# A change to a kernel

A Trainium2 kernel in raw Bass. Each change is traced through the code before it is run; then its result is given, and at the end why.

## The inputs

From the reference program:

~~~python
kernel_name = 'mk_conv_seq_d2_conv_nchw256_cc1be4'
~~~

The reference program's inputs, by name, type and shape:

~~~text
x: float32 [32, 256, 32, 32]
L0_conv_Wg: float32 [128, 256]
L0_conv_bg: float32 [128]
L0_conv_Wth: float32 [128, 256]
L0_conv_bth: float32 [128]
L0_conv_Wph: float32 [128, 256]
L0_conv_bph: float32 [128]
L0_conv_Ww: float32 [256, 128]
L0_conv_bw: float32 [256]
L0_conv_gamma: float32 [256]
L0_conv_beta: float32 [256]
L1_conv_weights: float32 [256, 256, 3, 3]
L1_conv_gamma: float32 [256]
L1_conv_beta: float32 [256]
~~~

## The kernel

This version passes the check below. Parts that the changes do not touch are left out, as marked.

~~~python
from contextlib import ExitStack
import concourse.bass as bass
from concourse import mybir
fp32 = mybir.dt.float32
fp16 = mybir.dt.float16
bf16 = mybir.dt.bfloat16
fp8 = mybir.dt.float8e4
u8 = mybir.dt.uint8
i16 = mybir.dt.int16
ALU = mybir.AluOpType
ACT = mybir.ActivationFunctionType
AX = mybir.AxisListType
P = 128
B, C, H, W = 32, 256, 32, 32
IC = C // 2
N = H * W
KT = C // P
HALF = 512
NH = N // HALF
NT = N // P
NQ = 4
QW = N // NQ
RH = H // NH
HP, WP = H + 2, W + 2
TAPS = 9
WJ = W // 2
PLANES = 4
PLANE_ORDER = (1, 2, 0, 3)
# ... lines 29 to 34 stand in the diff
W_S, TH_S, PH_S, G_S, Y_S, WW_S = 2.0**10, 2.0**6, 2.0**6, 2.0**6, 2.0**8, 2.0**9
TH_F = TH_S / W_S
G_F = G_S / W_S
SCORE_F = 1.0 / (TH_S * PH_S)
Y_F = Y_S / G_S
WY_F = 1.0 / (Y_S * WW_S)
def wait_count(eng, sem, value):
    if isinstance(value, int) and value <= 0:
        return
    eng.wait_ge(sem, value)
def wait_alone(eng, sem, value):
    wait_count(eng, sem, value)
    if not isinstance(value, int):
        eng.sem_inc(carrier[eng.engine], 1)
carrier = {}
def pairs(eng, first, last, emit, peel_front, peel_back, unroll=2):
    for b in range(first, first + peel_front):
        emit(b, b % unroll, b // unroll)
    lo, hi = first + peel_front, last + 1 - peel_back
    assert (hi - lo) % unroll == 0
    if hi > lo:
        with eng.Fori(0, (hi - lo) // unroll) as turn:
            for u in range(unroll):
                b = lo + u
                emit(turn * unroll + b, b % unroll, turn + b // unroll)
    for b in range(hi, last + 1):
        emit(b, b % unroll, b // unroll)
def build(nc, x, wgT, wthT, wphT, wwT, bg, bth, bph, bw, gamma0, beta0, w_cin, w_cout, gamma1, beta1, out):
    with ExitStack() as ctx:
        ctx.enter_context(nc.allow_non_contiguous_dma(reason="columns of parameters"))
        def sb(name, shape, dt, stack=ctx):
            return stack.enter_context(nc.sbuf_tensor(name, shape, dt))
        def sem(name):
            return ctx.enter_context(nc.semaphore(name))
        y_dram = nc.dram_tensor("y_scratch", [B, P, 2, N], fp16, kind="Internal").ap()
        z_dram = nc.dram_tensor("z_scratch", [B, KT, P, N], fp32, kind="Internal").ap()
# ... lines 71 to 73 left out
        wproj = sb("wproj", [P, 3, KT, 2, IC], fp16)
        ww16 = sb("ww16", [P, 2, C], fp16)
        wu = sb("wu", [P, KT, 3, PLANES, C], fp8)
        b_ic = sb("b_ic", [P, 3], fp32)
        b_ics = sb("b_ics", [P, 3], fp32)
        ch0 = sb("ch0", [P, 3, KT], fp32)
        ch1 = sb("ch1", [P, 2, KT], fp32)
# ... lines 81 to 87 stand in the diff
        a0 = sb("a0", [P, KT], fp32)
        c0 = sb("c0", [P, KT], fp32)
# ... lines 90 to 100 stand in the diff
        x32 = sb("x32", [P, 2, KT, N], fp32, pa)
        x16 = sb("x16", [P, 2, 2, KT, N], fp16, pa)
        t32 = sb("t32", [P, 2, HALF], fp32, pa)
        tp16 = sb("tp16", [P, 2, 2, 2, N], fp16, pa)
        g16 = sb("g16", [P, 2, 2, NT, IC], fp16, pa)
        negmax = sb("negmax", [P, 2], fp32, pa)
        shift = sb("shift", [P, 2], fp32, pa)
# ... lines 108 to 113 stand in the diff
        p16_lo = p16[:, :, 1].bitcast(bf16)
        pT_part = (pT[:, 0:NT], pT[:, NT:2 * NT].bitcast(bf16))
        def x_part(par, a, c, cols):
# ... lines 117 to 126 stand in the diff
        tout = zb.ap().rearrange("p a k n -> p (a k) n")
        psum = ctx.enter_context(nc.psum_tensor("psum", [P, 8, HALF], fp32))
        S = [psum[:, 0:2, :], psum[:, 2:4, :]]
        YB = [psum[:, 4, 0:QW], psum[:, 5, 0:QW]]
        M = [psum[:, 6, :], psum[:, 7, :]]
        w_loaded, b_loaded, wc_loaded = sem("w_loaded"), sem("b_loaded"), sem("wc_loaded")
        whi_ready, wlo_ready, bias_ready, conv_w_ready, alpha_ready = (
            sem("whi_ready"), sem("wlo_ready"), sem("bias_ready"), sem("conv_w_ready"), sem("alpha_ready"))
        x_loaded, xh_ready, xl_ready = [sem(f"x_loaded{i}") for i in range(2)], sem("xh_ready"), sem("xl_ready")
        x_first, warm_ready = sem("x_first"), sem("warm_ready")
        g_done, gh_ready, gl_ready = sem("g_done"), sem("gh_ready"), sem("gl_ready")
        tp_done, t32_ready, tph_ready, tpl_ready = sem("tp_done"), sem("t32_ready"), sem("tph_ready"), sem("tpl_ready")
        s_done, max_ready, shift_ready, exp_done = sem("s_done"), sem("max_ready"), sem("shift_ready"), sem("exp_done")
        recip_ready, phi_ready, plo_ready = (
            sem("recip_ready"), sem("p_hi_ready"), sem("p_lo_ready"))
# ... lines 142 to 148 stand in the diff
        xb_loaded = [sem(f"xb_loaded{i}") for i in range(2)]
        yb_loaded = [sem(f"yb_loaded{i}") for i in range(2)]
        z_stored = [sem(f"z_stored{i}") for i in range(2)]
        v_stored = [sem(f"v_stored{i}") for i in range(2)]
        z_kept, v_dve, v_pool = sem("z_kept"), sem("v_dve"), sem("v_pool")
        wyb_done, z_ready, sign_ready = sem("wyb_done"), sem("z_ready"), sem("sign_ready")
        conv_done = [sem(f"conv_done{o}") for o in range(KT)]
        conv_stats = [sem(f"conv_stats{o}") for o in range(KT)]
        m_copied = [sem(f"m_copied{o}") for o in range(KT)]
        uv_ready = [sem(f"uv_ready{o}") for o in range(KT)]
# ... lines 159 to 164 stand in the diff
            carrier[e.engine] = sem(f"waited_{e.engine.name}")
        block = ctx.enter_context(nc.Block())
        def phase_a(eng, emit):
            pairs(eng, -2, B, emit, peel_front=4, peel_back=5)
        def in_batch(b, low=0, high=B - 1):
            return not isinstance(b, int) or low <= b <= high
        Y_EVAC = {0: (-1, 1), 2: (-1, 2), 4: (-1, 3), 6: (0, 0)}
        Y_RUN = {0: (-1, 2), 2: (-1, 3), 4: (0, 0), 6: (0, 1)}
        X_SPLIT = {3: (0, 0), 5: (0, 1), 7: (0, 2), 0: (-1, 3)}
        X_SPLIT_LO = {4: (0, 0), 6: (0, 1), 0: (-1, 2), 1: (-1, 3)}
        def wcols(part, parts):
            return slice(part * TAPS * C // parts, (part + 1) * TAPS * C // parts)
        def transform(eng, plane, par):
            d = [img[:, par, :, 1:1 + H, k:k + W - 1:2] for k in range(4)]
            left, right, op = ((d[0], d[2], ALU.subtract), (d[1], d[2], ALU.add),
                               (d[2], d[1], ALU.subtract), (d[1], d[3], ALU.subtract))[plane]
# ... lines 181 to 193 stand in the diff
            eng.dma_start(x32[:, 0, 0], x_v[0, :, 0]).then_inc(x_first, 16)
            eng.dma_start(x32[:, 0, 1], x_v[0, :, 1]).then_inc(x_loaded[0], 16)
            for i, w in enumerate((wthT, wphT, wgT)):
                eng.dma_start(wst[:, i], w.rearrange("(k p) i -> p k i", p=P)).then_inc(w_loaded, 16)
            eng.dma_start(wwst[:, :], wwT).then_inc(w_loaded, 16)
            for i, v in enumerate((bth, bph, bg)):
                eng.dma_start(b_ic[:, i:i + 1], v.rearrange("(p a) -> p a", a=1)).then_inc(b_loaded, 16)
            for i, v in enumerate((bw, gamma0, beta0)):
                eng.dma_start(ch0[:, i], v.rearrange("(k p) -> p k", p=P)).then_inc(b_loaded, 16)
            for i, v in enumerate((gamma1, beta1)):
                eng.dma_start(ch1[:, i], v.rearrange("(k p) -> p k", p=P)).then_inc(b_loaded, 16)
# ... lines 205 to 207 left out
            def load_y(b, par):
                eng.dma_start(yb[:, par], y_dram[b]).then_inc(yb_loaded[par], 16)
            def turn(b, par, _):
                for t in range(NT):
                    bt, nt = (b, t - 1) if t else (b - 1, NT - 1)
                    if in_batch(bt):
                        wait_alone(eng, plo_ready, NT * bt + nt + 1)
                        wait_alone(eng, y_done, NQ * (bt - 1) + nt // 2 + 1)
                        eng.dma_start_transpose(
                            pT[:, :, nt * P:(nt + 1) * P],
                            p16[:, nt % RING].rearrange("p a n -> p (a n)")).then_inc(pT_ready[nt], 16)
# ... lines 219 to 224 stand in the diff
                    if isinstance(b, int) and (b, t) == (-1, 3):
                        eng.dma_start(wconv[:, :, :], w_cin.rearrange("(k p) n -> p k n", p=P)).then_inc(wc_loaded, 16)
                    if isinstance(b, int) and b == B - 4 and t >= 4:
                        k, cols = (t - 4) // 2, wcols((t - 4) % 2, 2)
                        eng.wait_ge(conv_w_ready, 4)
                        eng.dma_start(wconv[:, k, cols], w_cout[k * P:(k + 1) * P, cols]).then_inc(wcout_loaded, 16)
                    if isinstance(b, int) and b in (B - 3, B - 2) and t == 2:
# ... lines 232 to 237 left out
            def turn_b1(b, par, n):
# ... lines 239 to 249 left out
                if in_batch(b - 1, 0, B - 3):
                    wait_alone(eng, v_dve, 2 * b)
                    wait_alone(eng, v_pool, 2 * b)
                    eng.dma_start(v_dram[b - 1], v8[:, 1 - par].rearrange("p a k h w -> p (a k h w)").bitcast(u8)).then_inc(
# ... lines 254 to 259 left out
            def load_z(b, r, half):
                eng.dma_start(zin[:, r], z_dram[b, half]).then_inc(z_loaded[r], 16)
            def load_v(b, par):
                eng.dma_start(v8[:, par].rearrange("p a k h w -> p (a k h w)").bitcast(u8), v_dram[b]).then_inc(
                    v_loaded[par], 16)
            for half in range(KT):
                first = half * B
# ... lines 267 to 291 stand in the diff
                    k = NT * b + t
                    if t >= 4 and in_batch(b + 1):
                        j = t - 4
                        eng.wait_ge(tph_ready, 4 * (b + 1) + j + 1)
                        cols = slice((j % 2) * HALF, (j % 2 + 1) * HALF)
                        eng.tensor_tensor(tp16[:, 1 - par, j // 2, 1, cols], t32[:, j % 2],
                                          tp16[:, 1 - par, j // 2, 0, cols], ALU.subtract).then_inc(tpl_ready, 1)
                    if in_batch(b):
                        eng.wait_ge(max_ready, k + 1)
                        wait_alone(eng, exp_done, k - 1)
                        eng.tensor_scalar(shift[:, t % 2:t % 2 + 1], negmax[:, t % 2:t % 2 + 1],
                                          SCORE_F, None, ALU.mult).then_inc(shift_ready, 1)
                    if t in X_SPLIT_LO and in_batch(b + 2 + X_SPLIT_LO[t][0]):
                        db, c = X_SPLIT_LO[t]
                        xp, cols = (par + db) % 2, slice((c % 2) * HALF, (c % 2 + 1) * HALF)
                        if isinstance(b, int) and b + 2 + db == 0 and c % 2:
                            continue
                        eng.wait_ge(xh_ready, 4 * (b + 2 + db) + c + 1)
                        eng.tensor_tensor(x_part(xp, 1, c // 2, cols), x32[:, xp, c // 2, cols],
                                          x_part(xp, 0, c // 2, cols), ALU.subtract).then_inc(xl_ready, 1)
                    if t - 1 in Y_EVAC and in_batch(b + Y_EVAC[t - 1][0]):
                        db, q = Y_EVAC[t - 1]
                        yp, cols = (par + db) % 2, slice(q * QW, (q + 1) * QW)
                        eng.wait_ge(yh_ready, NQ * (b + db) + q + 1)
# ... lines 316 to 322 stand in the diff
            for row in (0, HP - 1):
                eng.memset(v8[:, :, :, :, row, :].rearrange("p r a k w -> p (r a k) w"), 0.0).then_inc(border_ready, 1)
            def sums(half, i):
                eng.wait_ge(m_copied[half], 2 * i + 2)
                wait_count(eng, s_ready[half], 2 * i)
                eng.tensor_tensor(mm[:, 2], mm[:, 0], mm[:, 1], ALU.add).then_inc(uv_ready[half], 1)
                eng.tensor_tensor(mm[:, 3], mm[:, 0], mm[:, 1], ALU.subtract).then_inc(
                    uv_ready[half], 1)
            def turn_b1(b, par, n):
                if in_batch(b - 1):
                    wait_count(eng, v_stored[1 - par], 16 * (n - 1 + par))
                    wait_count(eng, conv_done[0], PLANES * (b - 2))
# ... lines 335 to 342 left out
        def _(eng):
            eng.wait_ge(warm_ready, 1)
            eng.activation(warm[:, 1:2], warm[:, 0:1], ACT.Exp)
            def turn(b, par, n):
                for t in range(NT):
                    k = NT * b + t
                    bt, nt = (b, t - 1) if t else (b - 1, NT - 1)
                    if isinstance(b, int) and (b, t) == (-1, 1):
# ... lines 351 to 354 left out
                        eng.activation(ww16[:, 0], wwst[:, :], ACT.Copy, scale=WW_S).then_inc(whi_ready, 1)
                    if 1 <= t <= 2 and in_batch(b):
                        eng.wait_ge(g_done, 2 * b + t)
                        wait_count(eng, y_done, NQ * (b - 1))
                        eng.activation(g16[:, par, 0, 4 * t - 4:4 * t].rearrange("p a i -> p (a i)"), M[t - 1], ACT.Copy,
                                       scale=G_F).then_inc(gh_ready, 1)
                    if 3 <= t <= 6 and in_batch(b + 1):
                        j = t - 3
                        if isinstance(b, int) and b == -1 and j == 0:
                            eng.wait_ge(bias_ready, 1)
                        eng.wait_ge(tp_done, 4 * (b + 1) + j + 1)
                        wait_count(eng, tpl_ready, 4 * (b + 1) + j - 1)
                        eng.activation(t32[:, j % 2], M[j % 2], ACT.Identity, bias=b_ics[:, j // 2:j // 2 + 1],
                                       scale=TH_F).then_inc(t32_ready, 1)
# ... lines 369 to 377 stand in the diff
                        bo = bt if nt >= RING else bt - 1
                        wait_count(eng, pT_ready[(nt - RING) % NT], 16 * (bo + 1))
                        eng.activation(p16[:, nt % RING, 0], p32[:, nt % 2], ACT.Copy,
                                       scale=rden[:, nt % 2:nt % 2 + 1]).then_inc(phi_ready, 1)
                    if t in X_SPLIT and in_batch(b + 2 + X_SPLIT[t][0]):
                        db, c = X_SPLIT[t]
                        xp, cols = (par + db) % 2, slice((c % 2) * HALF, (c % 2 + 1) * HALF)
                        first_image = isinstance(b, int) and b + 2 + X_SPLIT[t][0] == 0
                        if first_image and c == 0:
                            eng.wait_ge(x_first, 16)
                        elif c == (2 if first_image else 0):
                            wait_count(eng, g_done, 2 * (b + 1))
                            eng.wait_ge(x_loaded[xp], 16 * (n + 2 + db))
                        eng.activation(x_part(xp, 0, c // 2, cols), x32[:, xp, c // 2, cols], ACT.Copy).then_inc(xh_ready, 1)
                    if in_batch(b):
                        eng.wait_ge(shift_ready, k + 1)
                        wait_count(eng, plo_ready, k - 1)
                        eng.activation(p32[:, t % 2], S[t % 2].rearrange("p a n -> p (a n)"), ACT.Exp,
                                       bias=shift[:, t % 2:t % 2 + 1], scale=SCORE_F,
                                       accum_out=den[:, t % 2:t % 2 + 1]).then_inc(exp_done, 1)
                    if isinstance(b, int) and b == 1 and t >= 4:
                        k, cols = (t - 4) // 2, wcols((t - 4) % 2, 2)
# ... lines 400 to 412 left out
            def turn_b1(b, par, n):
                if in_batch(b - 2):
                    copy_m(0, b - 2, [psum[:, 4 + a] for a in range(PLANES)])
                if in_batch(b):
                    for i in range(4):
                        o, h = i // 2, i % 2
                        if i == 0:
                            wait_count(eng, v_dve, 2 * (b - 1))
                            wait_count(eng, v_pool, 2 * (b - 1))
                        wait_alone(eng, z_ready, 4 * b + i + 1)
                        eng.activation(img[:, par, o, 1 + h * RH:1 + (h + 1) * RH, 1:1 + W],
                                       zb[:, par, o, h * HALF:(h + 1) * HALF].rearrange("p (r w) -> p r w", w=W),
                                       ACT.Sign, bias=c0[:, o:o + 1], saturate=False).then_inc(sign_ready, 1)
# ... lines 426 to 428 left out
            for half in range(KT):
                first = half * B
                eng.wait_ge(var_ready, 2 + half)
                eng.activation(fold[:, 1, half:half + 1, 1], fold[:, 1, half:half + 1, 0], ACT.Sqrt).then_inc(sqrt_ready, 1)
# ... lines 433 to 439 stand in the diff
                    if half == 0:
                        copy_m(1, i, [psum[:, 4 * (r % 2) + a] for a in range(PLANES)])
                output_turns(eng, half, turn_out)
        @block.vector
        def _(eng):
            steps = [0]
            def chain(ins):
                steps[0] += 1
                ins.then_inc(dve_step, 1)
                eng.wait_ge(dve_step, steps[0])
            for c in (1, 3):
                cols = slice((c % 2) * HALF, (c % 2 + 1) * HALF)
                eng.wait_ge(xh_ready, c + 1)
# ... lines 453 to 464 left out
            eng.tensor_scalar(b_ics[:, 2:3], b_ic[:, 2:3], Y_S, None, ALU.mult).then_inc(bias_ready, 1)
            def weight_step(i):
# ... lines 467 to 470 left out
                if step < 2:
                    chain(eng.tensor_copy(wu[:, k, :, 3 * step], g[2 * step]))
                elif step == 2:
                    chain(eng.tensor_tensor(wsum[:, 0], g[0], g[2], ALU.add))
                elif step < 5:
                    chain(eng.tensor_tensor(wsum[:, step - 2], wsum[:, 0], g[1], ALU.subtract if step == 4 else ALU.add))
# ... lines 477 to 486 stand in the diff
                    bt, nt = (b, t - 1) if t else (b - 1, NT - 1)
                    if in_batch(bt):
                        eng.wait_ge(exp_done, k)
                        eng.reciprocal(rden[:, nt % 2:nt % 2 + 1], den[:, nt % 2:nt % 2 + 1]).then_inc(recip_ready, 1)
                    if 2 <= t <= 3 and in_batch(b):
                        j = t - 2
                        eng.wait_ge(gh_ready, 2 * b + j + 1)
                        eng.scalar_tensor_tensor(g16[:, par, 1, 4 * j:4 * j + 4].rearrange("p a i -> p (a i)"), M[j], G_F,
                                                 g16[:, par, 0, 4 * j:4 * j + 4].rearrange("p a i -> p (a i)"),
                                                 op0=ALU.mult, op1=ALU.subtract).then_inc(gl_ready, 1)
                    if t >= 4 and in_batch(b + 1):
                        j = t - 4
                        eng.wait_ge(t32_ready, 4 * (b + 1) + j + 1)
                        if j == 0:
                            wait_count(eng, s_done, NT * b)
                        eng.tensor_copy(tp16[:, 1 - par, j // 2, 0, (j % 2) * HALF:(j % 2 + 1) * HALF],
                                        t32[:, j % 2]).then_inc(tph_ready, 1)
# ... lines 504 to 517 stand in the diff
                        eng.tensor_reduce(negmax[:, t % 2:t % 2 + 1], S[t % 2].rearrange("p a n -> p (a n)"),
                                          AX.X, ALU.max, negate=True).then_inc(max_ready, 1)
                    if in_batch(bt):
                        eng.wait_ge(phi_ready, k)
# ... lines 522 to 527 stand in the diff
                            weight_step(place)
                        elif place < WEIGHT_STEPS + KT * 4:
                            k, part = (place - WEIGHT_STEPS) // 4, (place - WEIGHT_STEPS) % 4
                            eng.wait_ge(wcout_loaded, 64)
# ... lines 532 to 566 stand in the diff
                for e in range(2):
                    eng.wait_ge(uv_ready[half], 2 * i + e + 1)
                    wait_alone(eng, conv_done[half], PLANES * i + 3 + e)
                    eng.tensor_tensor(pairs_of[:, :, :, e], mm[:, 2 + e].rearrange("p (r j) -> p r j", j=WJ),
                                      banks[PLANE_ORDER[2 + e]].rearrange("p (r j) -> p r j", j=WJ),
                                      ALU.subtract if e else ALU.add).then_inc(s_ready[half], 1)
                eng.wait_ge(s_ready[half], 2 * i + 2)
                for h in range(NH):
                    eng.bn_stats(stats1[:, half, NH * b + h], s_all[:, b, h * HALF:(h + 1) * HALF]).then_inc(
                        conv_stats[half], 1)
            def turn_b1(b, par, n):
                if in_batch(b - 1):
                    wait_count(eng, v_stored[1 - par], 16 * (n - 1 + par))
                    wait_count(eng, conv_done[0], PLANES * (b - 2))
# ... lines 581 to 585 left out
                if in_batch(b):
                    for i in range(4):
# ... lines 588 to 595 left out
                        cols = slice(h * HALF, (h + 1) * HALF)
                        eng.scalar_tensor_tensor(zb[:, par, o, cols], psum[:, i], a0[:, o:o + 1], xb[:, par, o, cols],
                                                 op0=ALU.mult, op1=ALU.add).then_inc(z_ready, 1)
                if in_batch(b - 2):
                    results(0, b - 2, b - 2, [psum[:, 4 + a] for a in range(PLANES)])
            b1_turns(eng, turn_b1, B + 1)
# ... lines 602 to 623 stand in the diff
                    eng.tensor_tensor(tout[:, r], tout[:, r], z, ALU.add).then_inc(out_ready, 1)
                    if half == 0:
                        results(1, i, b, [psum[:, 4 * (r % 2) + a] for a in range(PLANES)])
                output_turns(eng, half, turn_out)
        @block.tensor
        def _(eng):
            def three(dst, stat, mov, first, last):
                eng.matmul(dst, stat(0), mov(0), start=first, stop=False)
                eng.matmul(dst, stat(0), mov(1), start=False, stop=False)
                return eng.matmul(dst, stat(1), mov(0), start=False, stop=last)
            def y_part(b, par, q, second):
                n = NQ * b + q
                if not second:
                    eng.wait_ge(pT_ready[2 * q], 16 * (b + 1))
                    eng.wait_ge(pT_ready[2 * q + 1], 16 * (b + 1))
                    eng.wait_ge(gl_ready, 2 * (b + 1))
                    wait_count(eng, y32_ready, n - 1)
                cols = slice(q * QW, (q + 1) * QW)
                for m in range(4 * second, 4 * second + 4):
                    last = three(YB[q % 2], lambda a: g16[:, par, a, m], lambda a: pT_part[a][:, m, cols],
# ... lines 644 to 649 stand in the diff
                    o, h = i // 2, i % 2
                    wait_count(eng, z_ready, 4 * (b - 1) + i + 1)
                    three(psum[:, i], lambda a: ww16[:, a, o * P:(o + 1) * P],
                          lambda a: yb[:, par, a, h * HALF:(h + 1) * HALF], True, True).then_inc(wyb_done, 1)
            def turn(b, par, _):
                for t in range(NT):
                    k = NT * b + t
                    if isinstance(b, int) and (b, t) == (B, 2):
                        eng.wait_ge(exp_done, NT * B)
                        wy_again(0, 0, 0)
                    if in_batch(b):
# ... lines 661 to 663 left out
                        rows = slice(t * P, (t + 1) * P)
                        for stat, mov in ((0, 0), (0, 1), (1, 0)):
                            for h in range(NH):
                                last = eng.matmul(S[t % 2][:, h], tp16[:, par, 0, stat, rows],
                                                  tp16[:, par, 1, mov, h * HALF:(h + 1) * HALF],
                                                  start=(stat == 0 and mov == 0), stop=(stat == 1))
                        last.then_inc(s_done, 1)
                    db, q = Y_RUN[t - t % 2]
# ... lines 672 to 681 stand in the diff
                                last = three(M[t][:, m * IC:(m + 1) * IC], lambda a: x_part(par, a, c, rows),
                                             lambda a: wproj[:, 2, c, a], c == 0, c == KT - 1)
                        last.then_inc(g_done, 1)
                    if 2 <= t <= 5 and in_batch(b + 1):
                        j = t - 2
                        if j == 0:
                            eng.wait_ge(xl_ready, 4 * (b + 2))
                            if isinstance(b, int) and b == -1:
                                eng.wait_ge(wlo_ready, 2)
                        if j < 2:
                            wait_count(eng, gl_ready, 2 * b + j + 1)
                        else:
                            eng.wait_ge(t32_ready, 4 * (b + 1) + j - 1)
                        cols = slice((j % 2) * HALF, (j % 2 + 1) * HALF)
                        for c in range(KT):
# ... lines 697 to 716 stand in the diff
                        made, who = (DVE_PLANES, v_dve) if a in DVE_PLANES else (POOL_PLANES, v_pool)
                        wait_alone(eng, who, 2 * b + made.index(a) + 1)
                    wait_alone(eng, m_copied[half] if i < 2 else s_ready[half], 2 * before + i % 2 + 1)
                    for c in range(KT):
                        for dy in range(3):
                            last = eng.matmul(banks[a], wu[:, c, dy, a, half * P:(half + 1) * P],
# ... lines 723 to 729 stand in the diff
                if in_batch(b, 1):
                    wy_again(b, par, n)
                if in_batch(b - 2):
                    conv(0, v8[:, par], b - 2, [psum[:, 4 + a] for a in range(PLANES)], b - 3)
# ... lines 734 to 763 left out
~~~

## The check

Each version is built for the chip and then run in the instruction-level simulator with its race detector on. The run must end, and the outputs must be finite and agree with the reference within bounds. A version can fail by a data race, a semaphore race, a deadlock, NaN or inf, wrong values, a read of memory that it has not written, or a refusal by the build. The simulator fills memory that was never written with NaN and refuses most reads of bytes that still belong to an earlier tile.

## Change 1, to the kernel above

~~~diff
--- before.py
+++ after.py
@@ -29,6 +29,7 @@
 DVE_PLANES, POOL_PLANES = (1, 0), (2, 3)
 VSIZE = PLANES * KT * HP * WJ
 KEPT = B // 2
+LATE_B, LATE_C = 3, 2
 WEIGHT_STEPS = 14
 RING = 4
 EPS = 1e-5
@@ -81,7 +82,10 @@
         alpha = sb("alpha", [P, KT], fp32)
         warm = sb("warm", [P, 2], fp32)
         wabs = sb("wabs", [P, KT, 4], fp32)
-        stats0 = sb("stats0", [P, KT, B * NH, 6], fp32)
+        alpha2 = sb("alpha2", [P, KT], fp32)
+        alpha_g = sb("alpha_g", [P, KT], fp32)
+        stats_y = sb("stats_y", [P, B * NQ, 6], fp32)
+        mean_y = sb("mean_y", [P, 2], fp32)
         stats1 = sb("stats1", [P, KT, B * NH, 6], fp32)
         aggr = sb("aggr", [P, 2, KT, 2], fp32)
         fold = sb("fold", [P, 2, KT, 10], fp32)
@@ -90,11 +94,20 @@
         a1 = sb("a1", [P, KT], fp32)
         c1 = sb("c1", [P, KT], fp32)
         xb = sb("xb", [P, 2, KT, N], fp32)
-        yb = sb("yb", [P, 2, 2, N], fp16)
-        img = sb("img", [P, 2, KT, HP, WP], fp8)
+        b1 = ExitStack()
+        yb = sb("yb", [P, 2, 2, N], fp16, b1)
+        img = sb("img", [P, 2, KT, HP, WP], fp8, b1)
+        b1.close()
+        late_b = sb("late_b", [P, 4 * N * 2 + 2 * KT * HP * WP], u8)
+        late_b32 = late_b[:, 0:LATE_B * N * 4].bitcast(fp32).rearrange("p (a n) -> p a n", n=N)
         pa = ExitStack()
         wst = sb("wst", [P, 3, KT, IC], fp32, pa)
         wwst = sb("wwst", [P, C], fp32, pa)
+        gram = sb("gram", [P, 2, IC], fp32, pa)
+        ones = sb("ones", [P, 1], fp32, pa)
+        xmean = sb("xmean", [P, KT], fp32, pa)
+        xmean16 = sb("xmean16", [P, KT], fp16, pa)
+        y_shift = sb("y_shift", [P, 2], fp32, pa)
         wconv = sb("wconv", [P, KT, TAPS * C], fp32, pa)
         wsign = sb("wsign", [P, KT, TAPS, C], fp8, pa)
         wsum = sb("wsum", [P, 3, 3, C], bf16, pa)
@@ -108,6 +121,8 @@
         den = sb("den", [P, 2], fp32, pa)
         rden = sb("rden", [P, 2], fp32, pa)
         p32 = sb("p32", [P, 2, N], fp32, pa)
+        w_t = p32[:, 0, 0:C]
+        second = p32[:, 1, 0:IC]
         p16 = sb("p16", [P, RING, 2, N], fp16, pa)
         pT = sb("pT", [P, 2 * NT, N], fp16, pa)
         x16_lo = x16[:, :, 1].bitcast(bf16)
@@ -117,10 +132,15 @@
             return x16_lo[:, par, c, cols] if a else x16[:, par, 0, c, cols]
         y32 = sb("y32", [P, 2, QW], fp32, pa)
         y16 = sb("y16", [P, 2, 2, N], fp16, pa)
+        yT = sb("yT", [P, 2 * NT, IC], fp16, pa)
         pa.close()
         s_all = sb("s_all", [P, B, N], i16)
         zb = sb("zb", [P, 2, KT, N], fp32)
-        v8 = sb("v8", [P, 2, PLANES, KT, HP, WJ], fp8)
+        b2 = ExitStack()
+        v8 = sb("v8", [P, 2, PLANES, KT, HP, WJ], fp8, b2)
+        b2.close()
+        late_c = sb("late_c", [P, 2 * VSIZE], u8)
+        late_c32 = late_c[:, 0:LATE_C * N * 4].bitcast(fp32).rearrange("p (a n) -> p a n", n=N)
         mm = sb("mm", [P, 4, HALF], fp32)
         zc = sb("zc", [P, KEPT, N], fp32)
         zin = xb.ap().rearrange("p a k n -> p (a k) n")
@@ -142,7 +162,10 @@
         pT_ready = [sem(f"pT_ready{t}") for t in range(NT)]
         y_done, y32_ready, yh_ready, yl_ready, y_stored = (
             sem("y_done"), sem("y32_ready"), sem("yh_ready"), sem("yl_ready"), sem("y_stored"))
-        wy_done, wy_stats = sem("wy_done"), sem("wy_stats")
+        xmean_ready, shift_done, y_bias_ready = sem("xmean_ready"), sem("shift_done"), sem("y_bias_ready")
+        yT_ready, gram_done, gram_added = sem("yT_ready"), sem("gram_done"), sem("gram_added")
+        second_ready, product_done, w_t_ready, moments_done = (
+            sem("second_ready"), sem("product_done"), sem("w_t_ready"), sem("moments_done"))
         dve_step, sqrt_ready, var_ready = sem("dve_step"), sem("sqrt_ready"), sem("var_ready")
         norm0_ready, norm1_ready = sem("norm0_ready"), sem("norm1_ready")
         border_ready, wu_ready, wcout_loaded = sem("border_ready"), sem("wu_ready"), sem("wcout_loaded")
@@ -159,6 +182,7 @@
         s_ready = [sem(f"s_ready{o}") for o in range(KT)]
         v_loaded = [sem(f"v_loaded{i}") for i in range(2)]
         z_loaded = [sem(f"z_loaded{i}") for i in range(4)]
+        late_b_loaded, late_c_loaded = sem("late_b_loaded"), sem("late_c_loaded")
         tout_ready, out_ready = sem("tout_ready"), sem("out_ready")
         out_stored = [sem(f"out_stored{i}") for i in range(4)]
         for e in (nc.sync, nc.scalar, nc.gpsimd, nc.tensor, nc.vector):
@@ -181,13 +205,14 @@
             return eng.tensor_tensor(v8[:, par, plane, :, 1:1 + H, :], left, right, op, saturate=False)
         def b1_turns(eng, emit, last):
             pairs(eng, 0, last, emit, peel_front=4, peel_back=last + 1 - B)
+        RINGED = B - KEPT - LATE_B - LATE_C
         def output_turns(eng, half, emit):
             if half == 0:
-                pairs(eng, 0, B - 1, lambda i, r, n: emit(i, B - 1 - i, r, n, False), peel_front=4, peel_back=4, unroll=4)
+                pairs(eng, 0, B - 1, lambda i, r, n: emit(i, B - 1 - i, r, n), peel_front=4, peel_back=4, unroll=4)
             else:
-                pairs(eng, 0, KEPT - 1, lambda i, r, n: emit(i, 2 * i + 1, r, n, False),
-                      peel_front=4, peel_back=4, unroll=4)
-                pairs(eng, KEPT, B - 1, lambda i, r, n: emit(i, 2 * (i - KEPT), r, n, True),
+                pairs(eng, 0, KEPT - 1, lambda i, r, n: emit(i, 2 * i + 1, r, n),
+                      peel_front=KEPT, peel_back=0, unroll=4)
+                pairs(eng, KEPT, B - 1, lambda i, r, n: emit(i, 2 * (i - KEPT), r, n),
                       peel_front=0, peel_back=0, unroll=4)
         @block.sync
         def _(eng):
@@ -219,6 +244,11 @@
                     if t == 6 and in_batch(b - 1):
                         wait_alone(eng, yl_ready, NQ * b)
                         eng.dma_start(y_dram[b - 1], y16[:, 1 - par]).then_inc(y_stored, 16)
+                    if t == 7 and in_batch(b - 1):
+                        wait_alone(eng, yl_ready, NQ * b)
+                        wait_alone(eng, gram_done, b - 1)
+                        eng.dma_start_transpose(
+                            yT[:, :, :], y16[:, 1 - par].rearrange("p a n -> p (a n)")).then_inc(yT_ready, 16)
                     if t == 2 and in_batch(b + 3, 2):
                         wait_alone(eng, xl_ready, 4 * (b + 2))
                         eng.dma_start(x32[:, 1 - par], x_v[b + 3]).then_inc(x_loaded[1 - par], 16)
@@ -267,25 +297,36 @@
                 for r in range(4):
                     wait_count(eng, out_ready, first - 3 + r)
                     load_z(2 * r + 1 if half else B - 1 - r, r, half)
+                if half == 0:
+                    eng.wait_ge(v_dve, 2 * B)
+                    eng.wait_ge(v_pool, 2 * B)
+                    for i in range(LATE_B):
+                        eng.dma_start(late_b32[:, i], z_dram[2 * (RINGED + i) + 1, 1]).then_inc(late_b_loaded, 16)
+                else:
+                    eng.wait_ge(conv_done[1], PLANES * B)
+                    for i in range(LATE_C):
+                        eng.dma_start(late_c32[:, i], z_dram[2 * (RINGED + LATE_B + i) + 1, 1]).then_inc(
+                            late_c_loaded, 16)
                 def next_v(i, b, r):
                     if half == 0 and in_batch(i + 2):
                         wait_alone(eng, conv_done[1], PLANES * (i + 1))
                         load_v(b - 2, 1 - r % 2)
-                def turn_out(i, b, r, _, keep):
-                    if isinstance(i, int) and i < 2:
-                        next_v(i, b, r)
+                def turn_out(i, b, r, _):
+                    next_v(i, b, r)
                     wait_alone(eng, out_ready, first + i + 1)
                     eng.dma_start(out_v[b, half], tout[:, r]).then_inc(out_stored[r], 16)
-                    if not keep and in_batch(i + 4, high=KEPT - 1 if half else B - 1):
-                        load_z(b + 8 if half else b - 4, r, half)
-                    if not isinstance(i, int) or i >= 2:
-                        next_v(i, b, r)
+                    if half == 0 and in_batch(i + 4):
+                        load_z(b - 4, r, half)
+                    if half == 1 and in_batch(i + 4, high=RINGED - 1) and isinstance(i, int):
+                        load_z(b + 8, r, half)
                 output_turns(eng, half, turn_out)
             for r in range(4):
                 eng.wait_ge(out_stored[r], 16 * KT * B // 4)
         @block.gpsimd
         def _(eng):
             eng.memset(warm[:, 0:1], 0.0).then_inc(warm_ready, 1)
+            eng.memset(ones[:, :], 1.0)
+            eng.memset(gram[:, :, :], 0.0).then_inc(gram_added, 1)
             eng.memset(img[:, :, :, :, :], 0.0).then_inc(border_ready, 1)
             def turn(b, par, _):
                 for t in range(NT):
@@ -316,7 +357,7 @@
                         eng.tensor_tensor(y16[:, yp, 1, cols], y32[:, q % 2], y16[:, yp, 0, cols],
                                           ALU.subtract).then_inc(yl_ready, 1)
             phase_a(eng, turn)
-            eng.wait_ge(wy_stats, 4 * B)
+            eng.wait_ge(gram_added, B + 1)
             eng.wait_ge(y_stored, 16 * B)
             eng.wait_ge(alpha_ready, KT * 4)
             eng.wait_ge(wu_ready, 4)
@@ -369,9 +410,11 @@
                     if t in Y_EVAC and in_batch(b + Y_EVAC[t][0]):
                         db, q = Y_EVAC[t]
                         count = NQ * (b + db) + q
+                        if isinstance(b, int) and b == 0:
+                            eng.wait_ge(y_bias_ready, 1)
                         eng.wait_ge(y_done, count + 1)
                         wait_count(eng, yl_ready, count - 1)
-                        eng.activation(y32[:, q % 2], YB[q % 2], ACT.Identity, bias=b_ics[:, 2:3],
+                        eng.activation(y32[:, q % 2], YB[q % 2], ACT.Identity, bias=y_shift[:, 1:2],
                                        scale=Y_F).then_inc(y32_ready, 1)
                     if in_batch(bt):
                         eng.wait_ge(recip_ready, k)
@@ -433,7 +476,7 @@
                 eng.wait_ge(norm1_ready, half + 1)
                 for i in range(2):
                     eng.wait_ge(z_stored[i], 16 * (B // 2))
-                def turn_out(i, b, r, n, _):
+                def turn_out(i, b, r, n):
                     wait_alone(eng, out_stored[r], 16 * (first // 4 + n))
                     eng.activation(tout[:, r], s_all[:, b], ACT.Identity, bias=c1[:, half:half + 1],
                                    scale=a1[:, half:half + 1]).then_inc(tout_ready, 1)
@@ -477,10 +520,10 @@
                 else:
                     a = step - 4
                     eng.tensor_scalar(wu[:, k, :, a], wsum[:, a], 0.5, None, ALU.mult, saturate=False).then_inc(wu_ready, 1)
-            def count_wy(b, h):
-                for o in range(KT):
-                    eng.wait_ge(wy_done, 4 * b + 2 * h + o + 1)
-                    eng.bn_stats(stats0[:, o, NH * b + h], M[o]).then_inc(wy_stats, 1)
+            def add_gram(b):
+                wait_count(eng, gram_done, b + 1)
+                eng.tensor_tensor(gram[:, :, :].rearrange("p a i -> p (a i)"), gram[:, :, :].rearrange("p a i -> p (a i)"),
+                                  M[0][:, 0:2 * IC], ALU.add).then_inc(gram_added, 1)
             def turn(b, par, _):
                 for t in range(NT):
                     k = NT * b + t
@@ -504,14 +547,13 @@
                     if t - 1 in Y_EVAC and in_batch(b + Y_EVAC[t - 1][0]):
                         db, q = Y_EVAC[t - 1]
                         eng.wait_ge(y32_ready, NQ * (b + db) + q + 1)
+                        eng.bn_stats(stats_y[:, NQ * (b + db) + q], y32[:, q % 2])
                         if q == 0:
-                            wait_count(eng, wy_done, 4 * (b - 1))
+                            wait_count(eng, yT_ready, 16 * (b - 1))
                             wait_count(eng, y_stored, 16 * (b - 1))
                         eng.tensor_copy(y16[:, (par + db) % 2, 0, q * QW:(q + 1) * QW], y32[:, q % 2]).then_inc(yh_ready, 1)
-                    if t == 7 and in_batch(b - 1):
-                        count_wy(b - 1, 0)
-                    if t == 0 and in_batch(b - 2):
-                        count_wy(b - 2, 1)
+                    if t == (1 if isinstance(b, int) and b == B else 7) and in_batch(b - 2):
+                        add_gram(b - 2)
                     if in_batch(b):
                         eng.wait_ge(s_done, k + 1)
                         wait_count(eng, shift_ready, k - 1)
@@ -522,6 +564,16 @@
                         eng.scalar_tensor_tensor(p16_lo[:, nt % RING], p32[:, nt % 2], rden[:, nt % 2:nt % 2 + 1],
                                                  p16[:, nt % RING, 0], op0=ALU.mult,
                                                  op1=ALU.subtract).then_inc(plo_ready, 1)
+                    if isinstance(b, int) and (b, t) == (-1, 4):
+                        eng.wait_ge(xh_ready, 4)
+                        chain(eng.tensor_reduce(xmean[:, :], x16[:, 0, 0], AX.X, ALU.add))
+                        eng.tensor_scalar(xmean16[:, :], xmean[:, :], 1.0 / N, None, ALU.mult).then_inc(xmean_ready, 1)
+                    if isinstance(b, int) and (b, t) == (-1, 7):
+                        eng.wait_ge(shift_done, 1)
+                        chain(eng.scalar_tensor_tensor(y_shift[:, 0:1], M[0][:, 0:1], Y_S / W_S, b_ics[:, 2:3],
+                                                       op0=ALU.mult, op1=ALU.add))
+                        eng.tensor_tensor(y_shift[:, 1:2], b_ics[:, 2:3], y_shift[:, 0:1],
+                                          ALU.subtract).then_inc(y_bias_ready, 1)
                     if isinstance(b, int) and b >= B - 4:
                         place = NT * (b - (B - 4)) + t
                         if place < WEIGHT_STEPS:
@@ -532,35 +584,41 @@
                             eng.tensor_reduce(wabs[:, k, part:part + 1], wconv[:, k, wcols(part, 4)], AX.X, ALU.add,
                                               apply_absolute_value=True).then_inc(alpha_ready, 1)
             phase_a(eng, turn)
-            count_wy(B - 1, 1)
-            def rsqrt_steps(layer, cols, scale2):
-                f = lambda i: fold[:, layer, cols, i]
-                if layer == 0:
-                    chain(eng.tensor_scalar(f(0), aggr[:, 0, cols, 1], scale2, EPS, ALU.mult, ALU.add))
-                else:
-                    chain(eng.tensor_tensor(f(6), alpha[:, cols], alpha[:, cols], ALU.mult))
-                    chain(eng.tensor_tensor(f(7), aggr[:, 1, cols, 1], f(6), ALU.mult))
-                    chain(eng.tensor_scalar(f(0), f(7), EPS, None, ALU.add))
+            add_gram(B - 1)
+            var_count = [0]
+            def root(between):
                 eng.sem_inc(var_ready, 1)
                 var_count[0] += 1
+                between()
                 eng.wait_ge(sqrt_ready, var_count[0])
+            def half_rstd(f):
                 chain(eng.reciprocal(f(2), f(1)))
                 chain(eng.tensor_tensor(f(3), f(0), f(2), ALU.mult))
                 chain(eng.tensor_tensor(f(4), f(1), f(3), ALU.add))
                 chain(eng.reciprocal(f(3), f(4)))
-                chain(eng.tensor_scalar(f(5), f(3), 2.0, None, ALU.mult))
-            var_count = [0]
-            both = slice(0, KT)
-            eng.wait_ge(wy_stats, 4 * B)
-            for o in range(KT):
-                chain(eng.bn_aggr(aggr[:, 0, o], stats0[:, o].rearrange("p a s -> p (a s)")))
-            rsqrt_steps(0, both, WY_F * WY_F)
             f = lambda i: fold[:, 0, :, i]
-            chain(eng.tensor_tensor(f(6), f(5), ch0[:, 1], ALU.mult))
-            chain(eng.tensor_scalar(a0[:, :], f(6), WY_F, None, ALU.mult))
-            chain(eng.scalar_tensor_tensor(f(7), aggr[:, 0, :, 0], WY_F, ch0[:, 0], op0=ALU.mult, op1=ALU.add))
-            chain(eng.tensor_tensor(f(8), ch0[:, 0], f(7), ALU.subtract))
-            chain(eng.tensor_tensor(f(9), f(8), f(6), ALU.mult))
+            chain(eng.tensor_scalar(f(6), ch0[:, 1], 2.0, None, ALU.mult))
+            chain(eng.bn_aggr(mean_y[:, :], stats_y[:, :, :].rearrange("p a s -> p (a s)")))
+            eng.wait_ge(gram_added, B + 1)
+            eng.scalar_tensor_tensor(second, gram[:, 1], 2.0, gram[:, 0], op0=ALU.mult,
+                                     op1=ALU.add).then_inc(second_ready, 1)
+            eng.wait_ge(product_done, 1)
+            eng.tensor_tensor(w_t, M[1][:, 0:C], wwst[:, :], ALU.mult).then_inc(w_t_ready, 1)
+            eng.wait_ge(moments_done, 1)
+            chain(eng.tensor_scalar(f(7), M[0][:, 0:KT], 1.0 / Y_S, None, ALU.mult))
+            chain(eng.tensor_tensor(f(8), f(7), f(7), ALU.mult))
+            eng.wait_ge(moments_done, 2)
+            chain(eng.scalar_tensor_tensor(f(9), YB[0][:, 0:KT], 1.0 / (B * N * Y_S * Y_S), f(8), op0=ALU.mult,
+                                           op1=ALU.subtract))
+            chain(eng.tensor_scalar(f(0), f(9), 0.0, EPS, ALU.max, ALU.add))
+            def mean_steps():
+                chain(eng.tensor_tensor(f(8), f(7), ch0[:, 0], ALU.add))
+                chain(eng.tensor_tensor(f(8), ch0[:, 0], f(8), ALU.subtract))
+            root(mean_steps)
+            half_rstd(f)
+            chain(eng.tensor_tensor(f(5), f(3), f(6), ALU.mult))
+            chain(eng.tensor_scalar(a0[:, :], f(5), WY_F, None, ALU.mult))
+            chain(eng.tensor_tensor(f(9), f(8), f(5), ALU.mult))
             eng.tensor_tensor(c0[:, :], f(9), ch0[:, 2], ALU.add).then_inc(norm0_ready, 1)
             def results(half, i, b, banks):
                 pairs_of = s_all[:, b].rearrange("p (r j e) -> p r j e", j=WJ, e=2)
@@ -602,22 +660,32 @@
             eng.wait_ge(alpha_ready, KT * 4)
             chain(eng.tensor_reduce(alpha[:, :], wabs[:, :, :], AX.X, ALU.add))
             chain(eng.tensor_scalar(alpha[:, :], alpha[:, :], 1.0 / (C * TAPS), None, ALU.mult))
+            chain(eng.tensor_tensor(alpha2[:, :], alpha[:, :], alpha[:, :], ALU.mult))
+            chain(eng.tensor_tensor(alpha_g[:, :], alpha[:, :], ch1[:, 0], ALU.mult))
+            chain(eng.tensor_scalar(alpha_g[:, :], alpha_g[:, :], 2.0, None, ALU.mult))
             for half in range(KT):
                 first = half * B
                 one = slice(half, half + 1)
+                f = lambda i: fold[:, 1, one, i]
                 eng.wait_ge(conv_stats[half], NH * B)
                 chain(eng.bn_aggr(aggr[:, 1, half], stats1[:, half].rearrange("p a s -> p (a s)")))
-                rsqrt_steps(1, one, None)
-                f = lambda i: fold[:, 1, one, i]
-                chain(eng.tensor_tensor(f(6), f(5), ch1[:, 0, one], ALU.mult))
-                chain(eng.tensor_tensor(a1[:, one], f(6), alpha[:, one], ALU.mult))
+                chain(eng.tensor_scalar(f(0), aggr[:, 1, one, 1], alpha2[:, one], EPS, ALU.mult, ALU.add))
+                root(lambda: None)
+                half_rstd(f)
+                chain(eng.tensor_tensor(a1[:, one], f(3), alpha_g[:, one], ALU.mult))
                 chain(eng.tensor_tensor(f(7), aggr[:, 1, one, 0], a1[:, one], ALU.mult))
                 chain(eng.tensor_tensor(f(8), ch1[:, 1, one], f(7), ALU.subtract))
                 eng.tensor_tensor(c1[:, one], f(8), c0[:, one], ALU.add).then_inc(norm1_ready, 1)
-                def turn_out(i, b, r, n, keep):
+                def turn_out(i, b, r, n):
                     eng.wait_ge(tout_ready, first + i + 1)
-                    if keep:
+                    if half == 1 and not isinstance(i, int):
                         z = zc[:, i - KEPT]
+                    elif half == 1 and i >= RINGED + LATE_B:
+                        z = late_c32[:, i - RINGED - LATE_B]
+                        eng.wait_ge(late_c_loaded, 16 * LATE_C)
+                    elif half == 1 and i >= RINGED:
+                        z = late_b32[:, i - RINGED]
+                        eng.wait_ge(late_b_loaded, 16 * LATE_B)
                     else:
                         z = zin[:, r]
                         eng.wait_ge(z_loaded[r], 16 * (first // 4 + n + 1))
@@ -644,6 +712,19 @@
                                  m == 0, m == NT - 1)
                 if second:
                     last.then_inc(y_done, 1)
+            def y_gram(b, turn_of):
+                eng.wait_ge(yT_ready, 16 * (b + 1))
+                if isinstance(turn_of, int) and turn_of > B:
+                    eng.wait_ge(gram_added, b + 1)
+                elif isinstance(turn_of, int) and turn_of >= B - 1:
+                    eng.wait_ge(gl_ready, 2 * min(turn_of, B - 1) + 1)
+                    eng.wait_ge(gram_added, b + 1)
+                else:
+                    eng.wait_ge(t32_ready, 4 * (turn_of + 1) + 3)
+                for m in range(NT):
+                    last = eng.matmul(M[0][:, 0:2 * IC].rearrange("p (a i) -> p a i", a=2), yT[:, m], yT[:, m::NT],
+                                      start=(m == 0), stop=(m == NT - 1))
+                last.then_inc(gram_done, 1)
             def wy_again(b, par, n):
                 eng.wait_ge(yb_loaded[par], 16 * (n + 1))
                 for i in range(4):
@@ -672,10 +753,12 @@
                     if in_batch(b + db):
                         y_part(b + db, (par + db) % 2, q, t % 2)
                     if t < 2 and in_batch(b):
-                        if isinstance(b, int) and b <= 1:
-                            eng.wait_ge(t32_ready, 4 * (b + 1))
-                        else:
-                            eng.wait_ge(wy_stats, 4 * (b - 1))
+                        eng.wait_ge(t32_ready, 4 * (b + 1))
+                        if t == 0:
+                            if isinstance(b, int) and b == 0:
+                                eng.wait_ge(y_bias_ready, 1)
+                            else:
+                                eng.wait_ge(gram_added, b - 1)
                         for m in range(4):
                             rows = slice((4 * t + m) * P, (4 * t + m + 1) * P)
                             for c in range(KT):
@@ -697,20 +780,27 @@
                             last = three(M[j % 2], lambda a: wproj[:, j // 2, c, a],
                                          lambda a: x_part(1 - par, a, c, cols), c == 0, c == KT - 1)
                         last.then_inc(tp_done, 1)
-                    if t >= 6 and in_batch(b - 1):
-                        h = t - 6
-                        eng.wait_ge(yl_ready, NQ * (b - 1) + 2 * (h + 1))
-                        for o in range(KT):
-                            if h == 1 or (isinstance(b, int) and b == B):
-                                wait_count(eng, wy_stats, 4 * (b - 1) + 2 * (h - 1) + o + 1)
-                            elif isinstance(b, int) and b == B - 1:
-                                eng.wait_ge(gl_ready, 2 * b + o + 1)
-                            else:
-                                eng.wait_ge(t32_ready, 4 * (b + 1) + 3 + o)
-                            last = three(M[o], lambda a: ww16[:, a, o * P:(o + 1) * P],
-                                         lambda a: y16[:, 1 - par, a, h * HALF:(h + 1) * HALF], True, True)
-                            last.then_inc(wy_done, 1)
+                    if isinstance(b, int) and (b, t) == (-1, 7):
+                        eng.wait_ge(xmean_ready, 1)
+                        eng.wait_ge(t32_ready, 4)
+                        for c in range(KT):
+                            last = eng.matmul(M[0][:, 0:1], wproj[:, 2, c, 0], xmean16[:, c:c + 1],
+                                              start=(c == 0), stop=(c == KT - 1))
+                        last.then_inc(shift_done, 1)
+                    if t == (0 if isinstance(b, int) and b == B else 6) and in_batch(b - 2):
+                        y_gram(b - 2, b)
             phase_a(eng, turn)
+            y_gram(B - 1, B + 1)
+            eng.wait_ge(gram_added, B + 1)
+            for o in range(KT):
+                last = eng.matmul(M[0][:, o:o + 1], wwst[:, o * P:(o + 1) * P], mean_y[:, 0:1], start=True, stop=True)
+            last.then_inc(moments_done, 1)
+            eng.wait_ge(second_ready, 1)
+            eng.matmul(M[1][:, 0:C], second, wwst[:, :], start=True, stop=True).then_inc(product_done, 1)
+            eng.wait_ge(w_t_ready, 1)
+            for o in range(KT):
+                last = eng.matmul(YB[0][:, o:o + 1], p32[:, 0, o * P:(o + 1) * P], ones[:, :], start=True, stop=True)
+            last.then_inc(moments_done, 1)
             def conv(half, v, b, banks, before):
                 for i, a in enumerate(PLANE_ORDER):
                     if half == 0:
@@ -723,7 +813,6 @@
                                               v[:, a, c, dy:dy + H].rearrange("p h w -> p (h w)"),
                                               start=(c == 0 and dy == 0), stop=(c == KT - 1 and dy == 2))
                     last.then_inc(conv_done[half], 1)
-            eng.wait_ge(wy_stats, 4 * B)
             eng.wait_ge(y32_ready, NQ * B)
             eng.wait_ge(wu_ready, 4)
             def turn_b1(b, par, n):
~~~

### Trace

1. The hunks in order.
 - Constants: adds `LATE_B, LATE_C = 3, 2`.
 - SBUF: `stats0` goes; `alpha2`, `alpha_g`, `stats_y`, `mean_y` come. `yb`/`img` go into a closed stack overlaid by `late_b`; `gram`, `ones`, `xmean`, `xmean16`, `y_shift`, `yT` join `pa`; `w_t` and `second` are views of `p32`; `late_c` overlays `v8`.
 - Semaphores: `wy_done`, `wy_stats` go; eleven statistics ones plus `late_b_loaded`, `late_c_loaded` come.
 - `output_turns`: loses `keep`, peels the second half's first 16 turns.
 - Sync: a transpose into `yT`, late loads, ring limits.
 - Pool: memsets of `ones` and `gram`; waits on `gram_added`.
 - Scalar: Y evacuation with bias `y_shift[:, 1:2]`.
 - Vector: `add_gram` for `count_wy`, `bn_stats` on `y32`, the shift steps, new norm arithmetic.
 - Tensor: `y_gram`, the shift matmul, three moment products, changed waits on M[0] and M[1].

2. Overlays. `yb` takes 2*2*1024*2 = 8192 bytes and `img` 2*2*34*34 = 4624, in all 12816, which is the size of `late_b`; three images need 12288. `late_c` has 2*4352 = 8704 bytes for 8192. Could a late load overwrite live bytes? For `late_b`, `eng.wait_ge(v_dve, 2 * B)` and the same on `v_pool` put it after the last image transform, which itself follows signs, z and the products reading `yb`. For `late_c`, `conv_done[1]` at `PLANES * B` follows the last read of `v8`. Both close.

3. Output rings. `RINGED` = 32-16-3-2 = 11. In the second half i = 0..10 use `zin`, 11..13 `late_b32[0..2]`, 14..15 `late_c32[0..1]`, and 16..31 are loop turns with `zc`. Loads inside the turns run for i+4 <= 10, so i = 0..6, plus the first four: 11 in all. The image loaded is b+8 = 2(i+4)+1, as needed. The late images are 2*11+1 = 23 and on, matching b = 2i+1.

4. The shift. At (-1,4) vector waits `xh_ready` 4, so both halves of image 0 are split; `chain` orders `xmean` before `xmean16`. Tensor at (-1,7) waits `xmean_ready` and `t32_ready` 4, so M[0] has been evacuated. Vector waits `shift_done`, chains `y_shift[:, 0:1]`, then increments `y_bias_ready`. The first products of b = 0 wait on that before rewriting M[0], and scalar's first Y evacuation waits before reading the bias. The stationary operand `wproj[:, 2, c, 0]` is written in omitted lines; its guard is not judged.

5. `yT`. On turn b, t = 7, sync waits `gram_done` b-1, meaning images 0..b-2 have been read out of `yT`. Tensor gives image b-2 at turn b, t = 6, or at t = 0 for b = 32. No cycle: sync on turn 32 needs 31, and image 30 is done at tensor's t = 0. Vector's `wait_count(eng, yT_ready, 16 * (b - 1))` protects the old image of the same `y16` parity. Both transposes on sync are one stream, so the Trainium skill's warning about two transposing streams does not apply.

6. M[0] in the loop. At b = 2, t = 6, `y_gram(0, 2)` waits `t32_ready` 15, the evacuation of j = 2. `add_gram(0)` then takes `gram_added` from 1 to 2, and at b = 3, t = 0 tensor waits for 2. A middle trip b = 10 waits at t = 0 for 9; memset plus images 0..7 is 9. At the end, `y_gram(30, 32)` waits `gl_ready` 63 and `gram_added` 31; `y_gram(31, 33)` waits 32. Each is met by counts already due.

7. Does the first `add_gram` see the pool memset? It waits only `gram_done` 1. Tensor at b = 2, t = 0 waited `gram_added` 1, and at that point only the memset can have made it 1, since vector's adds need a later `gram_done`. The memset is therefore ordered through tensor. `ones` precedes it on the same queue.

8. `bn_stats(stats_y...)` reads `y32` before the `tensor_copy` carrying `yh_ready`; the Trainium skill gives VectorE a strict FIFO, and scalar overwrites `y32` only after `yl_ready`, behind that copy.

9. Tail on tensor. After `y_gram(B - 1, B + 1)` comes `eng.wait_ge(gram_added, B + 1)`, then two matmuls with moving operand `mean_y[:, 0:1]`. Who writes `mean_y`? Only vector's `chain(eng.bn_aggr(mean_y[:, :], ...))`. Does the wait cover it? Vector's tail order is `add_gram(B - 1)`, then `chain(eng.tensor_scalar(f(6), ...))`, then `chain(eng.bn_aggr(mean_y...))`. The increments of `gram_added` are 1 from the memset and 32 from images 0..31, so 33 = B + 1 is reached when `add_gram(31)` completes, two instructions before `bn_aggr`.

10. Is another order hidden? `chain` increments `dve_step`, on which tensor does not wait. `second_ready` comes after `bn_aggr`, but tensor waits on it only after the two `mean_y` matmuls are issued. Vector waits for nothing from tensor between `add_gram(31)` and `bn_aggr`, so no return path exists. The Trainium skill's overview says engines run in parallel and synchronise only through semaphores. The write and the read of `mean_y` are therefore unordered. In time, the read would follow the 33rd increment at once, while vector still has f(6) and a 128-group aggregation to run, so the unwritten `mean_y` could also yield NaN.

11. The remaining tail. `second` is written in `p32` after the last low-part read on vector and after `phi_ready`; tensor waits `second_ready`. `w_t` is waited by `w_t_ready`; YB[0] is free since vector had seen every `y32_ready`. M[0] columns are read after `moments_done` 1. The fp32 matmuls pair fp32 with fp32. These hold.

12. Weighing. The late overlays, the rings, `yT` and the M[0] counts close. The `mean_y` matmuls lack any order after `bn_aggr` on every schedule. A detector working from ordering reports this as a data race at that access; NaN from unwritten bytes is the second possible face of the same fault. The forecast is a data race on `mean_y`.

Verdict before the run: it fails with a data race (chance of passing: 4 in 100).

### Result

The version read memory that it had not written, or went out of bounds.

~~~text
RuntimeError: Attempt to read data for sbuf tensor mean_y (id: 19) accessed memory that's uninitialized
~~~

## Trying a fix

Steps 9 and 10 found this fault: the message's `mean_y` (id: 19) is the moving operand of tensor's tail products, which follow `gram_added` 33 but not `bn_aggr`. Tensor must wait for `second_ready`, incremented behind the chained `bn_aggr`; the existing wait only needs to move ahead.

~~~diff
--- before.py
+++ after.py
@@ -793,8 +793,8 @@
             y_gram(B - 1, B + 1)
             eng.wait_ge(gram_added, B + 1)
+            eng.wait_ge(second_ready, 1)
             for o in range(KT):
                 last = eng.matmul(M[0][:, o:o + 1], wwst[:, o * P:(o + 1) * P], mean_y[:, 0:1], start=True, stop=True)
             last.then_inc(moments_done, 1)
-            eng.wait_ge(second_ready, 1)
             eng.matmul(M[1][:, 0:C], second, wwst[:, :], start=True, stop=True).then_inc(product_done, 1)
             eng.wait_ge(w_t_ready, 1)
~~~

Vector increments `second_ready` after waiting for `bn_aggr` through `dve_step`, so both `mean_y` reads come after its write. No cycle appears: vector reaches that increment without a product from the tensor tail, and `moments_done` keeps its counts 1 and 2. No memory is added. The remaining risk is a fault that the early stop hid, in the moment arithmetic, the overlays or the late loads; their printed counts close. Chance of passing: 88 in 100.

The patched version passed the check.

The run confirms that waiting for `second_ready` before the `mean_y` products suffices; the patched version was not run on a chip. It cures the fault and keeps the whole change, but gives up overlap of those products with the write of `second`. A semaphore of its own, raised after the wait that `chain` puts behind `bn_aggr`, would keep it. The forecast's "without a product from the tensor tail" is false: `add_gram(B - 1)` needs `y_gram(B - 1, B + 1)`, issued before the moved wait.

## Why change 1 failed

The deciding rule is the one that step 10 names: engines run in parallel and order each other only through semaphores. Before the change the printed lines had no such handover: Vector itself read what `bn_aggr` wrote, behind `chain`. Nothing orders the failing pair on a chip either, so the matmuls could multiply with leftover bytes and give a wrong mean and variance (not run).

The trace in hindsight. Steps 9 and 10 reached the right pair of instructions; step 12 named the wrong symptom. It ranked "a data race on `mean_y`" first and called the unwritten bytes "the second possible face of the same fault", assuming without a check that the detector would speak before the memory check. Step 10 already held the facts against this: "the read would follow the 33rd increment at once". `mean_y = sb("mean_y", [P, 2], fp32)` is neither overlaid nor written earlier, so the expected order makes the first read a read of unwritten memory. Step 10's "NaN" was also off: the simulator refused the read itself. Step 1 miscounted: the diff adds ten statistics semaphores, not eleven, which does not bear on the fault. The passing run of the patched version showed no second fault, and the trace named none.

To carry over. When a statistic is handed to another engine, check that the reader waits on a semaphore raised by the statistic's own write or by an instruction ordered after it, not on one raised earlier in that queue. If the buffer has that write alone and the reader is released before it, expect an uninitialized read as the first report.
